# A change to a kernel

A Trainium2 kernel in raw Bass. Each change is traced through the code before it is run; then its result is given, and at the end why.

## The inputs

From the reference program:

~~~python
kernel_name = 'mk_gnn_resnorm_d1_gnn_r16_6e1e0a'
~~~

The reference program's inputs, by name, type and shape:

~~~text
x: float32 [3125, 128]
src: int32 [103125]
dst: int32 [103125]
L0_gnn_Wq1: float32 [128, 512]
L0_gnn_bq1: float32 [512]
L0_gnn_Wk1: float32 [128, 512]
L0_gnn_bk1: float32 [512]
L0_gnn_Wv1: float32 [128, 512]
L0_gnn_bv1: float32 [512]
L0_gnn_Ws1: float32 [128, 512]
L0_gnn_bs1: float32 [512]
L0_gnn_Wq2: float32 [512, 256]
L0_gnn_bq2: float32 [256]
L0_gnn_Wk2: float32 [512, 256]
L0_gnn_bk2: float32 [256]
L0_gnn_Wv2: float32 [512, 256]
L0_gnn_bv2: float32 [256]
L0_gnn_Ws2: float32 [512, 128]
L0_gnn_bs2: float32 [128]
~~~

## The kernel

This version passes the check below. Parts that the changes do not touch are left out, as marked.

~~~python
import math
from contextlib import ExitStack
import concourse.bass as bass
import concourse.mybir as mybir
F32 = mybir.dt.float32
F16 = mybir.dt.float16
BF16 = mybir.dt.bfloat16
I32 = mybir.dt.int32
ALU = mybir.AluOpType
ACT = mybir.ActivationFunctionType
AX = mybir.AxisListType
N = 3125
# ... lines 13 to 39 left out
WD = 6
CB = 150
CA = -(-N // CB)
ROWS = WD * CA
# ... lines 44 to 48 left out
WG = 5
NWP = WG * C
SLOTS = KW * C
# ... lines 52 to 60 left out
LOG_SPLIT = ((0, 112), (112, ROWS))
# ... lines 62 to 66 left out
SCALE = float(C) ** -0.5
# ... lines 68 to 76 left out
def wait(eng, sem, value):
    if not (isinstance(value, int) and value <= 0):
        eng.wait_ge(sem, value)
# ... lines 80 to 90 left out
        ident = sb("ident", [C, C])
        s_seen = ctx.enter_context(nc.semaphore("wait_seen"))
        h_max = sb("h_max", [C, H1, NT, 1])
        with ExitStack() as lay:
            def sb1(name, shape, dt=F32):
                return lay.enter_context(nc.sbuf_tensor(name, shape, dt))
            K_room = sb1("KT1", [C, H1 * 2 * N], F16)
            layer1 = {
                "featT": sb1("xT", [C, 1, N]),
                "K_room": K_room,
                "KT": K_room[:, :].rearrange("c (h a n) -> c h a n", h=H1, a=2),
                "V": sb1("V1", [C, NT, H1, 2, C], F16),
                "v_back": sb1("v_back1", [C, H1 * C]),
                "Wq": sb1("Wq1_sb", [C, 1, H1 * C]),
                "Ws": sb1("Ws1_sb", [C, 1, H1 * C]),
                "bq": sb1("bq1_sb", [C, H1]),
                "bs": sb1("bs1_sb", [TP, H1 * C]),
            }
            done = mask_and_projections(nc, x, src, dst, Wk1, bk1, Wv1, bv1, Wq1, bq1, Ws1, bs1,
                                        ident, layer1, mask_dram)
            attention(nc, 1, H1, 1, layer1, mask_dram, ident, s_seen, done, hT_dram=hT_dram, h_max=h_max)
        with ExitStack() as lay:
            def sb2(name, shape, dt=F32):
                return lay.enter_context(nc.sbuf_tensor(name, shape, dt))
            layer2 = {
                "featT": sb2("hT", [C, H1, N]),
                "KT": sb2("KT2", [C, H2, 2, N], F16),
                "V": sb2("V2", [C, NT, H2, 2, C], F16),
                "v_back": sb2("v_back2", [C, H2 * C]),
                "Wq": sb2("Wq2_sb", [C, H1, H2 * C]),
                "Ws": sb2("Ws2_sb", [C, H1, C]),
                "bq": sb2("bq2_sb", [C, H2]),
            }
            xres = sb2("xres", [TP, NT, C])
            stats = sb2("stats", [TP, NT, 6])
            projections2(nc, x, bs2, xres, Wk2, bk2, Wv2, bv2, Wq2, bq2, Ws2, layer2, hT_dram, h_max, ident)
            attention(nc, 2, H2, H1, layer2, mask_dram, ident, s_seen, xres=xres, y=xres, stats=stats, out=out)
class Scales:
    def __init__(self, nc, sb, sem, layer, H, KC, W, v_row, bias_cols, v_back, abs_w, up, bank, ident):
        self.nc, self.H, self.KC, self.W = nc, H, KC, W
        self.v_row, self.cols = v_row, bias_cols
        self.v_back, self.abs_w, self.bank, self.ident = v_back, abs_w, bank, ident
        self.top = sb(f"feature_max{layer}", [C, KC])
        self.top_b = sb(f"feature_max_b{layer}", [C, KC, C])
        self.abs_rows = sb(f"bias_rows{layer}", [C, 3, H * C])
        self.up = up
        names = ("abs_weights", "feature_bounds", "bounds_summed", "ratio", "root", "scales", "scale_columns", "scaled")
        (self.s_abs, self.s_top, self.s_bound, self.s_ratio, self.s_root, self.s_up, self.s_colp, self.s_scaled) = (
            sem(f"{n}_ready{layer}") for n in names)
    def magnitudes(self, act):
        for i in range(3):
            act.activation(self.abs_w[:, i, :, :], self.W[i][:, :, :], ACT.Abs).then_inc(self.s_abs, 1)
            act.activation(self.abs_rows[:, i, :], self.v_row[:, :] if i == 2 else self.abs_rows[:, i, :], ACT.Abs).then_inc(self.s_abs, 1)
    def root(self, act):
        act.wait_ge(self.s_ratio, 1)
        act.activation(self.up[:, 0, :], self.up[:, 0, :], ACT.Sqrt).then_inc(self.s_root, 1)
    def bounds(self, pe):
        pe.wait_ge(self.s_abs, 6)
        pe.wait_ge(self.s_top, 1)
        for i in range(3):
            for k in range(self.KC):
                last = pe.matmul(self.bank[i][:, 0:self.H * C], self.top_b[:, k, :], self.abs_w[:, i, k, :],
                                 start=k == 0, stop=k == self.KC - 1)
            last.then_inc(self.s_bound, 1)
    def columns(self, pe):
        pe.wait_ge(self.s_up, 1)
        for i in range(2):
            for h in range(self.H):
                n = i * self.H + h
                last = pe.matmul(self.bank[4][:, n:n + 1], self.up[0:1, i, h * C:(h + 1) * C], self.ident[0:1, 0:1],
                                 start=True, stop=True)
        last.then_inc(self.s_colp, 1)
    def largest(self, dve, link, features):
        link(dve.tensor_reduce(self.top[:, :], features, AX.XY, ALU.max, apply_absolute_value=True))
        dve.tensor_copy(self.top_b[:, :, :], self.top[:, :].unsqueeze(2).broadcast_to([C, self.KC, C])
                        ).then_inc(self.s_top, 1)
    def power(self, dve, link, to, of):
        link(dve.tensor_scalar(to.bitcast(I32), of.bitcast(I32), EXPONENT, None, ALU.bitwise_and))
    def inverse(self, dve, link, to, of, sem=None):
        link(dve.tensor_scalar(to.bitcast(I32), of.bitcast(I32), -1, INVERSE, ALU.mult, ALU.add), sem)
# ... lines 171 to 176 stand in the diff
        for i in range(3):
            dve.wait_ge(self.s_bound, i + 1)
            ins = dve.scalar_tensor_tensor(bound[:, i, :], self.bank[i][:, 0:H * C], TINY, bound[:, i, :], ALU.max, ALU.add)
        link(ins)
        self.power(dve, link, up[:, 0, :], bound[:, 0, :])
        self.inverse(dve, link, up[:, 0, :], up[:, 0, :])
        dve.tensor_tensor(up[:, 0, :], bound[:, 1, :], up[:, 0, :], ALU.mult).then_inc(self.s_ratio, 1)
        self.power(dve, link, self.v_back[:, :], bound[:, 2, :])
        self.inverse(dve, link, up[:, 2, :], self.v_back[:, :])
        dve.tensor_scalar(self.v_back[:, :], self.v_back[:, :], 1.0 / (V_UP * P_UP), None, ALU.mult)
        link(dve.tensor_scalar(up[:, 2, :], up[:, 2, :], V_UP, None, ALU.mult))
    def scale_weights(self, dve, link):
        up, H = self.up, self.H
# ... lines 190 to 200 stand in the diff
        for i in range(2):
            b = self.cols[i]
            dve.tensor_tensor(b[:, :], b[:, :], self.bank[4][:, i * H:(i + 1) * H], ALU.mult).then_inc(self.s_scaled, 1)
        self.wait_scaled(dve)
    def wait_weights(self, eng):
        eng.wait_ge(self.s_scaled, 2)
    def wait_rows(self, eng):
        eng.wait_ge(self.s_scaled, 4)
    def wait_scaled(self, eng):
        eng.wait_ge(self.s_scaled, 6)
def mask_and_projections(nc, x, src, dst, Wk, bk, Wv, bv, Wq, bq, Ws, bs,
                         ident, L, mask_dram):
    xT, KT, V = L["featT"], L["KT"], L["V"]
    with ExitStack() as ctx:
        def sb(name, shape, dt=F32):
            return ctx.enter_context(nc.sbuf_tensor(name, shape, dt))
        def sem(name):
            return ctx.enter_context(nc.semaphore(name))
        Wk_sb, Wv_sb = sb("Wk1_sb", [C, 1, H1 * C]), sb("Wv1_sb", [C, 1, H1 * C])
        bk_sb, bv_sb = sb("bk1_sb", [C, H1]), sb("bv1_sb", [C, H1 * C])
        abs_w = sb("abs_w1", [C, 3, 1, H1 * C])
        k_room = L["K_room"][:, :].bitcast(F32)
        xres = k_room[0:TP, 0:NT * C].rearrange("p (t c) -> p t c", c=C)
        up_at = (H1 - 1) * N
        up = k_room[:, up_at:up_at + 3 * H1 * C].rearrange("c (i n) -> c i n", i=3)
        minus = sb("minus_ident", [C, C], F16)
        hot = sb("hot", [C, HOTS, PAIR * WB * KW * (ROWS + CB)], BF16)
        rel = sb("rel", [C, 2, NWP * KW, 2], F16)
        row_iota, col_iota = sb("row_iota", [C, ROWS], F16), sb("col_iota", [C, CB], F16)
        log = sb("log", [ROWS, LOGS, WB * CB])
        zeros = sb("zeros", [1, 512], BF16)
        pick = sb("pick", [96, C], BF16)
        bias_parts = sb("bias_parts", [96, H1 * C], BF16)
        bias_at = up_at + 3 * H1 * C
        bias_left = k_room[0:96, bias_at:bias_at + H1 * C]
        bias_high = [k_room[0:96, bias_at + (2 + i) * 256:bias_at + (3 + i) * 256].bitcast(BF16) for i in range(2, 4)]
        tiny = sb("tiny", [ROWS, 1])
        last_i, last = sb("last_i", [CP, CG], I32), sb("last", [CP, CG])
        first_dst = sb("first_dst", [CP, NWP], F16)
        ones, ones_f = sb("ones", [CP, 1], BF16), sb("ones_f", [C, 1])
        window_dst = sb("window_dst", [C, WG])
        chunk_f, skip = sb("chunk_f", [C, WG]), sb("skip_in_chunk", [C, WG])
        chunk_i, start_i = sb("chunk_i", [C, WG], I32), sb("start_i", [C, WG], I32)
        inside, many = sb("inside", [C, 1]), sb("many", [1, 1], I32)
        def late(t0, n, dt):
            return V[:, t0:t0 + n, :, :, :].rearrange("p t h a c -> p (t h a c)").bitcast(dt)
        below = V[0:CP, 0:7, :, :, :].rearrange("p t h a c -> p (t h a c)").bitcast(BF16)[:, 0:CG * NWP
                                                                   ].rearrange("p (g w) -> p g w", g=CG)
        got = [late(10, 3, I32)[:, 0:WG * SLOTS], late(13, 3, I32)[:, 0:WG * SLOTS]]
        digit = late(16, 3, F32)[:, 0:WG * SLOTS]
        row_v, col_v = late(19, 3, F32)[:, 0:WG * SLOTS], late(22, 3, F32)[:, 0:WG * SLOTS]
        probe = late(7, 2, I32)[:, 0:WG * CE]
        lower = late(0, 2, F32)[:, 0:WG * CE]
        valid = late(3, 3, F32)[:, 0:WG * SLOTS]
        ends_i = hot[0:CP, 1, 0:4 * CG * CE].bitcast(I32).rearrange("p (a n) -> p a n", a=2)
        ends_f = ends_i.bitcast(F32)
        high = hot[0:CP, 2, 0:2 * CG * CE].bitcast(F32)
        listed = rel[:, :, :, :].rearrange("e a n b -> e (a n b)").bitcast(F32)
        row_of, col_of = listed[0:CE, 0:NCH], listed[0:CE, NCH:2 * NCH]
        batch_iota = abs_w[0:CE, 0, 0, 0:WB * ROWS // 2].bitcast(F16)
        base = abs_w[0:CE, 1, 0, 0:NBAT]
        hot_flat = hot[0:CE, :, :].rearrange("e r n -> e (r n)")
        SH = WB * ROWS + CB
        slow_rows = [hot_flat[:, i * SH:i * SH + WB * ROWS] for i in range(2 * SLOW)]
        slow_cols = [hot_flat[:, i * SH + WB * ROWS:(i + 1) * SH] for i in range(2 * SLOW)]
        banks = ctx.enter_context(nc.psum_tensor("mask_banks", [C, 8, 512], F32))
        bank = [banks[:, i, :] for i in range(8)]
        s_last = sem("chunk_ends_loaded")
        s_x, s_wk, s_bias, s_late = (sem(n) for n in ("x_loaded", "weights_loaded", "bias_loaded", "late_loaded"))
        s_ident0, s_ident, s_minus, s_const = (sem(n) for n in ("ident_zeroed", "ident_ready", "minus_ready", "const_ready"))
        s_dve = sem("dve_chain")
        s_xtp, s_xt = sem("xT_in_psum"), sem("xT_ready")
        s_below, s_chunkp, s_chunk = sem("chunks_below_ready"), sem("chunks_counted"), sem("first_chunk_ready")
        s_probe = [sem(f"probe{n}_loaded") for n in range(WG)]
        s_start = sem("start_ready")
        s_got = [[sem(f"window_{end}{n}_loaded") for n in range(WG)] for end in ("dst", "src")]
        s_list, s_lp = sem("edge_values_ready"), sem("edge_values_in_psum")
        s_rel = [sem("row_values_ready"), sem("column_values_ready")]
        s_in, s_inp, s_many = sem("inside_ready"), sem("inside_in_psum"), sem("many_ready")
        s_hot, s_cnt, s_log = sem("hot_ready"), sem("count_in_psum"), sem("logarithm_ready")
        s_stored = [sem(f"mask_stored{i}") for i in range(LOGS)]
        s_pad = sem("value_pad_cleared")
        s_part, s_parts = sem("bias_part_chain"), sem("bias_parts_ready")
        s_up, s_hi = sem("unit_in_psum"), sem("unit_hi_ready")
# ... lines 285 to 289 left out
        scales = Scales(nc, sb, sem, 1, H1, 1, (Wk_sb, L["Wq"], Wv_sb), bv_sb,
                        (bk_sb, L["bq"]), L["v_back"], abs_w, up, [bank[5], bank[6], bank[7], None, bank[6]], ident)
# ... lines 292 to 297 left out
        HALF = PAIR * WB * KW * ROWS
# ... lines 299 to 308 left out
        def row_hot(b, n):
            at = (b % PAIR * WB * KW + n) * ROWS
# ... lines 311 to 314 left out
        def counts(u):
            return banks[0:ROWS, BANKS_PER * u:BANKS_PER * (u + 1), 0:PER_BANK * CB]
# ... lines 317 to 334 left out
        with nc.Block() as block:
            @block.sync
            def _(sp):
# ... lines 338 to 347 left out
                for i, b in enumerate((bk, bq)):
                    sp.dma_start(scales.abs_rows[:, i, :], b.partition_broadcast(C)).then_inc(s_rows, 16)
# ... lines 350 to 365 left out
            def _(act):
# ... lines 367 to 374 left out
                def unit(m, part):
                    psum, *to = unit_parts(m)
                    act.wait_ge((s_up, s_lowp)[part], m + 1)
# ... lines 378 to 380 left out
                    if kind == "K":
                        h = t // NP
                        if h == H1 - 1:
                            act.wait_ge(s_parts, 6)
# ... lines 385 to 395 left out
                scales.magnitudes(act)
                act.wait_ge(s_const, 5)
                for b in range(NBAT):
                    if b in LISTS_AT:
                        column_values(LISTS_AT.index(b) + 1)
                    if b == ROOT_AT:
                        scales.root(act)
                    if b == KV_FROM:
                        scales.wait_scaled(act)
                    logarithm(b)
                    if b in unit_of:
                        unit(unit_of[b], 0)
                    if low_of(b) is not None:
                        unit(low_of(b), 1)
                act.wait_ge(s_late, 32)
                act.wait_ge(s_many, 1)
                is_many = act.value_load(many[0:1, 0:1], min_val=0, max_val=1)
                with act.If(is_many > 0):
                    for i in range(LOGS):
                        act.wait_ge(s_stored[i], LOG_STORED * len(range(i, NBAT, LOGS)))
                    for which, ends in enumerate((dst, src)):
                        act.dma_start(ends_i[:, which, :], ends.rearrange("(p n) -> p n", p=CP)).then_inc(s_ends, 16)
                    stores = mask_dram.rearrange("(n w j) (a b) -> n (j a) w b", w=WB, j=WD, b=CB)
                    def general_store(b, u):
                        act.wait_ge(s_gcnt, b + 1)
                        act.activation(log[:, u, :].rearrange("p (a b) -> p a b", a=BANKS_PER), counts(u), ACT.Ln,
                                       bias=tiny[:, 0:1], scale=math.e).then_inc(s_glog, 1)
                        act.wait_ge(s_glog, b + (PAIRS + 1))
                        for r0, r1 in LOG_SPLIT:
                            act.dma_start(stores[bass.ds(b, 1), r0:r1, :, :].rearrange("n p w b -> (n p) w b"),
                                          log[r0:r1, u, :].rearrange("p (w b) -> p w b", b=CB)).then_inc(s_gstored, 16)
                        act.wait_ge(s_gstored, b * LOG_STORED + LOG_STORED)
                    general_store(0, 0)
                    with act.Fori(0, NBAT // PAIRS) as i:
                        for u in range(PAIRS):
                            general_store(PAIRS * i + (u + 1), (u + 1) % PAIRS)
            @block.gpsimd
            def _(pool):
                pool.iota(first_dst[:, :], [[WD, NWP]], base=-int(MID), channel_multiplier=0,
                          allow_small_or_imprecise_dtypes=True).then_inc(s_const, 1)
                pool.memset(ones[:, :], 1.0).then_inc(s_const, 1)
                pool.iota(window_dst[:, :], [[WD * C, WG]], base=0, channel_multiplier=WD,
                          allow_small_or_imprecise_dtypes=True).then_inc(s_const, 1)
                pool.memset(ident[:, :], 0.0).then_inc(s_ident0, 1)
                pool.wait_ge(s_ident0, 1)
                pool.affine_select(out=ident[:, :], in_=ident[:, :], compare_op=ALU.not_equal, fill=1.0, base=0,
                                   pattern=[[-1, C]], channel_multiplier=1).then_inc(s_ident, 1)
                pool.memset(ones_f[:, :], 1.0).then_inc(s_const, 1)
                pool.memset(tiny[:, :], NO_COUNT).then_inc(s_const, 1)
                pool.iota(row_iota[:, :], [[1, ROWS]], base=0, channel_multiplier=0,
                          allow_small_or_imprecise_dtypes=True).then_inc(s_const, 1)
                pool.iota(col_iota[:, :], [[1, CB]], base=0, channel_multiplier=0,
                          allow_small_or_imprecise_dtypes=True).then_inc(s_const, 1)
                pool.wait_ge(s_chunk, 1)
                def load_probe(n):
                    pool.indirect_dma_start(probe[:, n * CE:(n + 1) * CE], None, dst.rearrange("(c e) -> c e", e=CE),
                                            bass.IndirectOffsetOnAxis(ap=chunk_i[:, n:n + 1], axis=0)).then_inc(s_probe[n], 16)
                def load_slots(n):
                    for which, ends in enumerate((dst, src)):
                        pool.indirect_dma_start(got[which][:, n * SLOTS:(n + 1) * SLOTS], None,
                                                ends.rearrange("(e one) -> e one", one=1),
                                                bass.IndirectOffsetOnAxis(ap=start_i[:, n:n + 1], axis=0)
                                                ).then_inc(s_got[which][n], 16)
                load_probe(0)
                pool.wait_ge(s_chunk, 2)
                load_probe(1)
                pool.wait_ge(s_start, 1)
                load_slots(0)
                for n in range(2, WG):
                    load_probe(n)
                pool.wait_ge(s_start, 2)
                for n in range(1, WG):
                    load_slots(n)
                pool.wait_ge(s_ident, 1)
                pool.tensor_scalar(minus[:, :], ident[:, :], -1.0, None, ALU.mult).then_inc(s_minus, 1)
                pool.wait_ge(scales.s_bound, 3)
                pool.iota(batch_iota, [[1, WB * ROWS]], base=0, channel_multiplier=0,
                          allow_small_or_imprecise_dtypes=True).then_inc(s_const, 1)
                pool.iota(base, [[-WB * ROWS, NBAT]], base=0, channel_multiplier=0,
                          allow_small_or_imprecise_dtypes=True).then_inc(s_const, 1)
                pool.memset(pick[:, :], 0.0).then_inc(s_part, 1)
# ... lines 477 to 482 stand in the diff
                pool.tensor_copy(bias_high[0], bias).then_inc(s_part, 1)
                pool.wait_ge(s_part, 2)
                pool.tensor_copy(bias_parts[0:32, :], bias_high[0][0:32, :]).then_inc(s_parts, 1)
                pool.tensor_tensor(bias_left, bias, bias_high[0], ALU.subtract).then_inc(s_part, 1)
                pool.wait_ge(s_part, 3)
                pool.tensor_copy(bias_high[1], bias_left).then_inc(s_part, 1)
# ... lines 489 to 494 stand in the diff
                def link(ins, sem=None):
                    chain[0] += sem is None
                    ins.then_inc(sem or s_dve, 1)
                    dve.wait_ge(sem or s_dve, chain[0] if sem is None else 1)
                dve.memset(zeros[:, :], 0.0).then_inc(s_log, PAIRS)
                dve.memset(many[:, :], 0).then_inc(s_glog, PAIRS)
                dve.wait_ge(s_last, 16)
                link(dve.tensor_scalar(last[:, :], last_i[:, :], -MID, None, ALU.add))
                dve.wait_ge(s_const, 3)
                def chunks_below(w0, w1, g0, g1):
                    for g in range(g0, g1):
                        dve.tensor_scalar(below[:, g, w0 * C:w1 * C], first_dst[:, w0 * C:w1 * C], last[:, g:g + 1], None,
                                          ALU.is_gt).then_inc(s_below, 1)
                def first_chunks(w0, w1):
                    dve.wait_ge(s_chunkp, w1)
                    link(dve.tensor_scalar(chunk_f[:, w0:w1], chunks_psum(w0)[:, w0:w1], float(NCH - 1), None, ALU.min))
                    dve.tensor_copy(chunk_i[:, w0:w1], chunk_f[:, w0:w1]).then_inc(s_chunk, 1)
                chunks_below(0, 1, 0, CG)
                chunks_below(1, WG, 0, SOON)
                first_chunks(0, 1)
                chunks_below(1, WG, SOON, CG)
                first_chunks(1, WG)
                def first_slots(g0, g1):
                    for n in range(g0, g1):
                        dve.wait_ge(s_probe[n], 16)
                    G = g1 - g0
                    e0, e1 = g0 * CE, g1 * CE
                    link(dve.tensor_tensor(lower[:, e0:e1].rearrange("p (n e) -> p n e", n=G),
                                           probe[:, e0:e1].rearrange("p (n e) -> p n e", n=G),
                                           window_dst[:, g0:g1].unsqueeze(2).broadcast_to([C, G, CE]), ALU.is_lt))
                    link(dve.tensor_reduce(skip[:, g0:g1], lower[:, e0:e1].rearrange("p (n e) -> p n e", n=G), AX.X, ALU.add))
                    link(dve.scalar_tensor_tensor(skip[:, g0:g1], chunk_f[:, g0:g1], float(CE), skip[:, g0:g1], ALU.mult, ALU.add))
                    dve.tensor_scalar(start_i[:, g0:g1], skip[:, g0:g1], float(E - SLOTS), None, ALU.min).then_inc(s_start, 1)
                def slot_values(g0, g1):
                    for n in range(g0, g1):
                        for which in range(2):
                            dve.wait_ge(s_got[which][n], 16)
                    G = g1 - g0
                    a, b = g0 * SLOTS, g1 * SLOTS
                    link(dve.tensor_scalar(digit[:, a:b], got[1][:, a:b], 1.0 / CB, 0.5 / CB - 0.5, ALU.mult, ALU.add))
                    link(dve.tensor_scalar(digit[:, a:b], digit[:, a:b], BIG, BIG, ALU.add, ALU.subtract))
                    row3, dst3 = (v[:, a:b].rearrange("p (n e) -> p n e", n=G) for v in (row_v, got[0]))
                    link(dve.tensor_tensor(row3, dst3, window_dst[:, g0:g1].unsqueeze(2).broadcast_to([C, G, SLOTS]), ALU.subtract))
                    dve.scalar_tensor_tensor(row_v[:, a:b], row_v[:, a:b], float(CA), digit[:, a:b], ALU.mult, ALU.add).then_inc(s_list, 1)
                    dve.scalar_tensor_tensor(col_v[:, a:b], digit[:, a:b], -float(CB), got[1][:, a:b], ALU.mult, ALU.add).then_inc(s_list, 1)
                def row_values(n):
                    dve.wait_ge(s_lp, n + 1)
                    dve.tensor_scalar(window_values(0, n), psum_values(0), -FAR, FAR, ALU.max, ALU.min).then_inc(s_rel[0], 1)
                def hots(d):
                    windows = range(d * PAIR * WB, min((d + 1) * PAIR, NBAT) * WB)
                    for i in range(2):
                        dve.wait_ge(s_rel[i], windows[-1] // C + 1)
                    wait(dve, s_cnt, PAIR * (d - HOTS + 1))
                    n = len(windows) * KW
                    for kind, (iota, width) in enumerate(((row_iota, ROWS), (col_iota, CB))):
                        values = rel[:, kind, windows[0] * KW:windows[0] * KW + n, :]
                        dve.tensor_tensor(
                            hot[:, d % HOTS, kind * HALF:kind * HALF + n * width].rearrange("e (n m two) -> e n m two", n=n, two=2),
                            iota[:, :].rearrange("e (m two) -> e m two", two=2).unsqueeze(1).broadcast_to([C, n, width // 2, 2]),
                            values.unsqueeze(2).broadcast_to([C, n, width // 2, 2]), ALU.is_equal).then_inc(s_hot, 1)
                first_slots(0, 1)
                slot_values(0, 1)
                row_values(0)
                dve.wait_ge(s_const, 7)
                for b in range(NBAT):
                    if b % PAIR == 0:
                        hots(b // PAIR)
                    if b == 0:
                        first_slots(1, WG)
                    if b == LARGEST_AFTER:
                        dve.wait_ge(s_xt, len(x_groups))
                        scales.largest(dve, link, xT[:, :, :].rearrange("c k (t n) -> c k t n", n=TP))
                    if b == LISTS_AFTER:
                        slot_values(1, WG)
                    if b - 1 in LISTS_AT:
                        row_values(LISTS_AT.index(b - 1) + 1)
                    if b == SCALE_AFTER:
                        dve.wait_ge(s_bias, 32)
                        scales.scale_bounds(dve, link)
                    if b == ROOT_AT + 1:
                        scales.scale_weights(dve, link)
# ... lines 576 to 583 stand in the diff
                        dve.tensor_scalar(many[:, :], bank[CHUNK_BANK][0:1, 511:512], float(E), None, ALU.is_lt).then_inc(s_many, 1)
                        dve.memset(V[:, NT - 1, :, :, :], 0.0).then_inc(s_pad, 1)
                def ends_on_partitions(which):
                    for n, (of, g0, g1) in enumerate(e_groups):
                        if of == which:
                            dve.wait_ge(s_ep, n + 1)
                            to = (row_of, col_of)[which].rearrange("e (p g) -> e g p", g=CG)[:, g0:g1, :]
                            dve.tensor_copy(to, bank[EB[n % 2]][0:CE, 0:(g1 - g0) * CP].rearrange("e (g p) -> e g p", p=CP)
                                            ).then_inc(s_e, 1)
                dve.wait_ge(s_many, 1)
                is_many = dve.value_load(many[0:1, 0:1], min_val=0, max_val=1)
                with dve.If(is_many > 0):
                    dve.wait_ge(s_ends, 32)
                    dve.wait_ge(s_cnt, NBAT)
                    dve.wait_ge(s_const, CONSTS)
                    link(dve.tensor_scalar(high, ends_i[:, 1, :], 1.0 / CB, 0.5 / CB - 0.5, ALU.mult, ALU.add))
                    link(dve.tensor_scalar(high, high, BIG, BIG, ALU.add, ALU.subtract))
                    dve.scalar_tensor_tensor(ends_f[:, 0, :], ends_i[:, 0, :], float(CA), high, ALU.mult, ALU.add
                                             ).then_inc(s_ends_list, 1)
                    dve.scalar_tensor_tensor(ends_f[:, 1, :], high, -float(CB), ends_i[:, 1, :], ALU.mult, ALU.add
                                             ).then_inc(s_ends_list, 1)
                    for which in range(2):
                        ends_on_partitions(which)
                    dve.wait_ge(s_e, len(e_groups))
                    def general_hots(b, c, u):
                        for i in range(SLOW):
                            chunk = c * SLOW + i
                            dve.tensor_scalar(slow_rows[u * SLOW + i], batch_iota, row_of[:, bass.ds(chunk, 1)],
                                              base[:, bass.ds(b, 1)], ALU.subtract, ALU.is_equal)
                            ins = dve.tensor_scalar(slow_cols[u * SLOW + i], col_iota[0:CE, :], col_of[:, bass.ds(chunk, 1)],
                                                    None, ALU.is_equal)
                        ins.then_inc(s_ghot, 1)
                    with dve.Fori(0, NBAT) as b:
                        general_hots(b, 0, 0)
                        with dve.Fori(0, NCH // SLOW // 2) as c:
                            for u in range(2):
                                dve.wait_ge(s_gfree, b * (NCH // SLOW) + (2 * c + u + 1))
                                general_hots(b, 2 * c + u + 1, 1 - u)
                        dve.wait_ge(s_gfree, b * (NCH // SLOW) + NCH // SLOW)
            @block.tensor
            def _(pe):
                pe.wait_ge(s_const, 3)
                for n in range(WG):
                    pe.wait_ge(s_below, CG if n == 0 else 2 * CG)
                    for g in range(CG):
                        last_mm = pe.matmul(chunks_psum(n)[:, n:n + 1], below[:, g, n * C:(n + 1) * C], ones[:, :],
                                            start=g == 0, stop=g == CG - 1)
                    last_mm.then_inc(s_chunkp, 1)
                def list_transposes(n):
                    pe.wait_ge(s_list, 2 if n == 0 else 4)
                    for i in range(2):
                        wait(pe, s_rel[i], n)
                    if n > 0:
                        pe.wait_ge(scales.s_ratio, 1)
                    for i, values in enumerate((row_v, col_v)):
                        for k in range(KW):
                            ins = pe.transpose(bank[LIST_BANKS[i]][:, k * C:(k + 1) * C],
                                               values[:, n * SLOTS + k * C:n * SLOTS + (k + 1) * C], ident[:, :])
                    ins.then_inc(s_lp, 1)
                def unit(m):
                    wait(pe, s_lo, m - UNIT_BANKS + 1)
                    psum = unit_bank(m)
                    kind, t = order[m]
                    if kind == "K":
                        h, (a, b) = t // NP, PIECES[t % NP]
                        ins = pe.matmul(psum[:, 0:b - a], Wk_sb[:, 0, h * C:(h + 1) * C], xT[:, 0, a:b], start=True, stop=True,
                                        skip_group_check=True)
                    else:
                        r = width_of(t)
                        pe.wait_ge(s_parts, 6)
                        pe.matmul(psum[0:r, :], xT[:, 0, t * C:t * C + r], Wv_sb[:, 0, :], start=True, stop=False,
                                  skip_group_check=True)
                        ins = pe.matmul(psum[0:r, :], pick[:, 0:r], bias_parts[:, :], start=False, stop=True,
                                        skip_group_check=True)
                    ins.then_inc(s_up, 1)
                def unit_low(m):
                    psum, hi, _ = unit_parts(m)
                    pe.wait_ge(s_hi, m + 1)
                    kind, t = order[m]
                    r = C if kind == "K" else width_of(t)
# ... lines 664 to 674 left out
                for b in range(NBAT):
# ... lines 676 to 685 left out
                    if b == BOUNDS_AT:
                        pe.wait_ge(s_xt, len(x_groups))
                        scales.bounds(pe)
                    if b == ROOT_AT + 2:
                        scales.columns(pe)
# ... lines 691 to 695 left out
                    if b == KV_FROM:
                        scales.wait_weights(pe)
# ... lines 698 to 706 left out
                with pe.If(is_many > 0):
# ... lines 708 to 717 left out
                    def general_batch(b, u):
                        pe.wait_ge(s_glog, b + 1)
                        for j in range(BANKS_PER):
                            pe.matmul(counts(u)[:, j, :], zeros[:, 0:ROWS], zeros[:, 0:PER_BANK * CB], start=True, stop=False, skip_group_check=True)
                        CS = NCH // SLOW
                        def chunks(c, half):
                            pe.wait_ge(s_ghot, b * CS + (c + 1))
                            for i in range(SLOW):
                                for j in range(WB):
                                    ins = pe.matmul(window_counts(u, j, ROWS), slow_rows[half * SLOW + i][:, j * ROWS:(j + 1) * ROWS],
# ... lines 728 to 733 left out
                        for j in range(BANKS_PER):
                            ins = pe.matmul(counts(u)[:, j, 0:1], zeros[:, 0:ROWS], zeros[:, 0:1], start=False, stop=True,
# ... lines 736 to 741 left out
    return range(s_last.num, scales.s_scaled.num + 1)
def projections2(nc, x, bs2, xres, Wk, bk, Wv, bv, Wq, bq, Ws, L, hT_dram, h_max, ident):
    hT, KT, V = L["featT"], L["KT"], L["V"]
    with ExitStack() as ctx:
# ... lines 746 to 751 left out
        up = sb("scale_up2", [C, 3, H2 * C])
# ... lines 753 to 763 left out
        scales = Scales(nc, sb, sem, 2, H2, H1, (Wk_sb, L["Wq"], Wv_sb), bv_sb,
                        (bk_sb, L["bq"]), L["v_back"], abs_w, up, bank, ident)
        with nc.Block() as block:
            @block.sync
            def _(sp):
# ... lines 769 to 771 left out
                for i, b in enumerate((bk, bq)):
                    sp.dma_start(scales.abs_rows[:, i, :], b.partition_broadcast(C)).then_inc(s_rows, 16)
# ... lines 774 to 780 left out
            def _(act):
# ... lines 782 to 787 left out
                scales.magnitudes(act)
                scales.root(act)
                scales.wait_scaled(act)
# ... lines 791 to 808 left out
            def _(dve):
                chain = [0]
                def link(ins, sem=None):
                    chain[0] += sem is None
                    ins.then_inc(sem or s_dve, 1)
                    dve.wait_ge(sem or s_dve, chain[0] if sem is None else 1)
                link(dve.memset(V[:, NT - 1, :, :, :], 0.0))
                scales.largest(dve, link, h_max[:, :, :, :])
                dve.wait_ge(s_bias, 32)
                scales.scale(dve, link)
# ... lines 819 to 840 left out
            def _(pe):
                scales.bounds(pe)
                scales.columns(pe)
                scales.wait_weights(pe)
# ... lines 845 to 861 left out
def attention(nc, layer, H, KC, L, mask_dram, ident, s_seen, done=(), hT_dram=None, h_max=None, xres=None, y=None, stats=None, out=None):
    featT, KT, V, v_back, Wq, Ws, bq = (L[n] for n in ("featT", "KT", "V", "v_back", "Wq", "Ws", "bq"))
    W = H * C if layer == 1 else C
    with ExitStack() as ctx:
# ... lines 866 to 945 left out
        with nc.Block() as block:
# ... lines 947 to 1007 left out
            def _(pool):
# ... lines 1009 to 1022 left out
                def finish(t, h):
# ... lines 1024 to 1026 left out
                    pool.tensor_tensor(o, o, v_back[0:TP, h * C:(h + 1) * C], ALU.mult).then_inc(s_back, 1)
                    pool.wait_ge(s_w2, s + 1)
                    pool.wait_ge(s_back, s + 1).then_inc(s_seen, 1)
                    pool.tensor_scalar(o, o, weight[:, h % 2:h % 2 + 1], None, ALU.mult).then_inc(s_wtd, 1)
# ... lines 1031 to 1130 left out
            def _(dve):
                def clear_mask(t, p):
# ... lines 1133 to 1139 left out
                    dve.scalar_tensor_tensor(piece, piece, STEEP, piece, ALU.mult, ALU.min).then_inc(s_cleared, 1)
# ... lines 1141 to 1163 left out
                def weights(s, h, k):
# ... lines 1165 to 1167 left out
                    if k == 2:
                        dve.wait_ge(s_steps, 3 * s + 1)
                        dve.tensor_scalar(denom[:, :], all_total[:, :], (1.0 if layer == 1 else float(H2)) / P_UP,
                                          EPS_DENOM, ALU.mult, ALU.add).then_inc(s_steps, 1)
# ... lines 1172 to 1174 left out
                    if k == 4:
                        dve.wait_ge(s_steps, 3 * s + 3)
                        wait(dve, s_wtd, s - 1)
                        dve.tensor_scalar(weight[:, h % 2:h % 2 + 1], neg_max[:, h % 2:h % 2 + 1], NO_EDGE, inv[:, 0:1],
                                          ALU.is_lt, ALU.mult).then_inc(s_w2, 1)
# ... lines 1180 to 1200 left out
                def normed_rows(t):
                    g = next(n for n, (a, b) in enumerate(NORM_GROUPS) if a <= t < b)
                    dve.wait_ge(s_inv, g + 1)
                    dve.tensor_scalar(y[:, t, :], y[:, t, :], moments[:, t, 0:1], dev[:, t:t + 1],
                                      ALU.subtract, ALU.mult).then_inc(s_normed, 1)
# ... lines 1206 to 1375 left out
~~~

## The check

Each version is built for the chip and then run in the instruction-level simulator with its race detector on. The run must end, and the outputs must be finite and agree with the reference within bounds. A version can fail by a data race, a semaphore race, a deadlock, NaN or inf, wrong values, a read of memory that it has not written, or a refusal by the build. The simulator fills memory that was never written with NaN and refuses most reads of bytes that still belong to an earlier tile. The race detector takes semaphore waits and drains, with what follows from them, as order. Queue order serves between TensorE's matmuls and transposes, except in the row-tile case below; on another engine it does not order a compute instruction's write after an earlier compute instruction's read, whatever the distance. It also counts as data races, when nothing orders them, two engines on one PSUM bank and 32-partition quadrant, reads included; two matmuls from different row tiles of one tiling mode into one bank and quadrant; and two Pool instructions in which different Q7 cores both read or both write the same 16 partitions, the cores being counted from each operand's start partition. A wait on an engine's compute instruction covers its earlier compute instructions. Most reads of SBUF or PSUM bytes last written under another tensor's name are refused, padding included.

## Change 1, to the kernel above

~~~diff
--- before.py
+++ after.py
@@ -171,6 +171,7 @@
     def scale(self, dve, link):
         self.scale_bounds(dve, link)
         self.scale_weights(dve, link)
+        self.multiply_weights(dve)
         self.scale_columns(dve, link)
     def scale_bounds(self, dve, link):
         up, bound, H = self.up, self.abs_rows, self.H
@@ -190,11 +191,14 @@
         dve.wait_ge(self.s_root, 1)
         self.power(dve, link, up[:, 0, :], up[:, 0, :])
         self.inverse(dve, link, up[:, 1, :], up[:, 0, :], self.s_up)
+    def multiply_weights(self, eng):
+        up, H = self.up, self.H
+        eng.wait_ge(self.s_up, 1)
         for i in (0, 2, 1):
             w = self.W[i]
             factor = up[:, i, :].unsqueeze(1).broadcast_to([C, self.KC, H * C])
-            dve.tensor_tensor(w[:, :, :], w[:, :, :], factor, ALU.mult).then_inc(self.s_scaled, 1)
-        dve.tensor_tensor(self.v_row[:, :], self.v_row[:, :], up[:, 2, :], ALU.mult).then_inc(self.s_scaled, 1)
+            eng.tensor_tensor(w[:, :, :], w[:, :, :], factor, ALU.mult).then_inc(self.s_scaled, 1)
+        eng.tensor_tensor(self.v_row[:, :], self.v_row[:, :], up[:, 2, :], ALU.mult).then_inc(self.s_scaled, 1)
     def scale_columns(self, dve, link):
         H = self.H
         dve.wait_ge(self.s_colp, 1)
@@ -477,6 +481,8 @@
                 pool.wait_ge(s_part, 1)
                 for i in range(3):
                     pool.memset(pick[32 * i:32 * i + 1, :], 1.0).then_inc(s_parts, 1)
+                pool.wait_ge(s_parts, 3)
+                scales.multiply_weights(pool)
                 scales.wait_rows(pool)
                 pool.wait_ge(s_parts, 3)
                 bias = bv_sb[0:96, :]
@@ -489,6 +495,12 @@
                 pool.wait_ge(s_part, 4)
                 pool.tensor_copy(bias_parts[32:64, :], bias_high[1][32:64, :]).then_inc(s_parts, 1)
                 pool.tensor_tensor(bias_parts[64:96, :], bias_left[64:96, :], bias_high[1][64:96, :], ALU.subtract).then_inc(s_parts, 1)
+                pool.wait_ge(s_parts, 6)
+                pool.wait_ge(s_list, 4)
+                pool.tensor_scalar(valid, row_v, float(ROWS), None, ALU.is_lt).then_inc(s_part, 1)
+                pool.tensor_scalar(digit, row_v, 0.0, None, ALU.is_ge).then_inc(s_part, 1)
+                pool.wait_ge(s_part, 6)
+                pool.tensor_tensor(valid, valid, digit, ALU.mult).then_inc(s_part, 1)
             @block.vector
             def _(dve):
                 chain = [0]
@@ -576,8 +588,7 @@
                     if b == ROOT_AT + 5:
                         scales.scale_columns(dve, link)
                     if b == CHECK_AFTER:
-                        link(dve.tensor_scalar(valid, row_v, float(ROWS), None, ALU.is_lt))
-                        link(dve.scalar_tensor_tensor(valid, row_v, 0.0, valid, ALU.is_ge, ALU.mult))
+                        dve.wait_ge(s_part, 7)
                         dve.tensor_reduce(inside[:, :], valid, AX.X, ALU.add).then_inc(s_in, 1)
                     if b == CHECK_AFTER + 4:
                         dve.wait_ge(s_inp, 1)
~~~

### Trace

1. The hunks, in order.
 - `scale` (layer 2 path): adds `self.multiply_weights(dve)` between `scale_weights` and `scale_columns`.
 - `scale_weights` is split. The products on `W[0]`, `W[2]`, `W[1]` and `v_row` become `multiply_weights(eng)`, with a new `eng.wait_ge(self.s_up, 1)`. They keep their four increments of `s_scaled`.
 - Pool, layer 1: adds `wait_ge(s_parts, 3)` and `scales.multiply_weights(pool)` before `scales.wait_rows(pool)`.
 - Pool tail: waits on `s_parts` 6 and `s_list` 4, then writes `valid` and `digit` (views of `V`) from `row_v`, and takes `s_part` to 7.
 - DVE at `CHECK_AFTER`: two linked writes of `valid` become `dve.wait_ge(s_part, 7)`.

2. Layer 2 first. `scale` runs bounds, weights, products and columns, all on DVE. `scale_weights` ends with `self.inverse(..., self.s_up)`, whose `link` already waits `s_up` 1, so the new wait repeats it. `s_scaled` goes 1, 2, 3, 4 from the products, then 5, 6 from `scale_columns`, all on one engine in the former order. Layer 2 is unchanged in effect.

3. Operands of the products on Pool in layer 1. `W[i]`, `up` and `v_row` are SBUF tensors or views of SBUF, and all start at partition 0. PSUM is not touched, as the Trainium skill's GPSIMD page requires. `up[:, 2, :]` was finished by the `link(... V_UP ...)` in `scale_bounds`. `up[:, 0, :]` was finished by the linked `power`, and `up[:, 1, :]` is the instruction that raises `s_up`. Pool's wait for `s_up` 1 therefore covers all three factors.

4. Could ACT still be reading `W` or `v_row` in `magnitudes`? PE's `bounds` waits `s_abs` 6. DVE waits `s_bound` 3, raises `s_ratio`, then ACT raises `s_root`, then DVE raises `s_up`. Pool's write stands behind that whole chain, so this closes.

5. Who raises `s_scaled` in layer 1 now? Pool raises it four times: `W[0]`, `W[2]`, `W[1]`, `v_row`. DVE raises it twice in `scale_columns`, on `b[:, :]` for `i` = 0, 1. Before the change all six came from DVE in one program order, so value 2 meant the first two weights and value 4 meant `v_row`. The question is whether DVE's two can arrive among Pool's four.

6. What holds DVE back? At `ROOT_AT + 1` it calls `scale_weights`, which ends at the linked `s_up`. It no longer does the products. At `ROOT_AT + 5` it calls `scale_columns`, whose gate is `dve.wait_ge(self.s_colp, 1)`. `s_colp` comes from PE's `columns`, whose gate is `pe.wait_ge(self.s_up, 1)`; it reads `up` and `ident`. Neither gate names Pool or `s_scaled`. Both Pool's products and DVE's column products hang from the same `s_up` increment and are otherwise parallel.

7. Could other DVE work between those batches order them? `hots(b // PAIR)` waits `s_rel` and `s_cnt` for `PAIR * (d - HOTS + 1)`, which are row and column values and matmul counts of earlier batches. `row_values` waits `s_lp`. On PE the printed waits that depend on Pool's later work are `wait_weights` at `KV_FROM` and `s_parts` 6 in `V` units. `hot[0:CP, 2, ...]` shows `HOTS` is at least 3, so the DVE loop runs ahead of PE by whole groups. The value of `KV_FROM` and some PE lines are left out. Even if DVE waited on PE's pass through `wait_weights`, that would only show a total of 2 in `s_scaled`, not Pool's third and fourth increments.

8. Values by hand. After `s_up`, Pool does four products over `H1 * C` columns, while PE does `2 * H1` tiny matmuls and DVE two products of `H1` columns. Suppose Pool has finished `W[0]` only (1) when DVE adds its two (3). By count alone, `wait_weights`, `wait_ge(s_scaled, 2)`, would then be satisfied with one weight done. With Pool at 0 and DVE at 2, it would by count be satisfied with unscaled `Wk_sb`, though whether PE can be at that wait by then rests on `KV_FROM` and the PE lines left out. Next, `wait_rows(pool)`, `wait_ge(s_scaled, 4)`, can be met by Pool's four or by Pool's two plus DVE's two.
 In the second case Pool goes on to `bias = bv_sb[0:96, :]` and `pool.tensor_copy(bias_high[0], bias)` without a wait that covers the `v_row` product. `v_row` is `bv_sb`, so that read has lost its proof. The skill's GPSIMD page says completion gates only what waits on the semaphore and that Pool's queue order is no barrier between cores. The wait at 4 is the only wait between these two.

9. Does the wait at 6 remain sound? `wait_scaled` needs all six, and only six exist. ACT's wait at `KV_FROM` and DVE's at the end of `scale_columns` are unambiguous. The wait at 4 is ambiguous.

10. Deadlock? Pool waits `s_parts` 3, which its own memsets give, then `s_up`. Pool already depended on `s_scaled` 4 at that place, which lay behind `s_up`. DVE's wait for `s_scaled` 6 needs Pool's four, which need only `s_up`. No cycle is seen here.

11. Pool tail counts. `s_part` is 1 (pick), 2 (`bias_high[0]`), 3 (`bias_left`), 4 (`bias_high[1]`), then 5, 6 and 7. The wait for 6 covers both comparisons and 7 covers the product. `s_list` is 2 after the first window and 4 after `slot_values(1, WG)`, so `row_v` and the last reader of `digit` are done. The two comparisons equal the removed pair, since the product of 0/1 flags is the same.

12. Tail against `V` units: `valid` covers tiles 3 to 5 and `digit` tiles 16 to 18 of `V`. PE's `V` units are released at `s_parts` 6, the same point at which Pool goes on to write them. Which waits ACT makes before storing `V` tiles is partly in lines left out, so no finding is taken from it.

13. Weighing. The wait at 4 on Pool can be met by different sets of increments, because the increments of `scale_columns` are ordered after `s_up` and not after Pool's products. That is a property of the order graph on every schedule, whichever engine is faster in one run. A data race on `bv_sb` is its consequence and may be named instead. The forecast is that the semaphore race on `s_scaled` is reported first.

Verdict before the run: it fails with a semaphore race (chance of passing: 6 in 100).

### Result

The version failed with a semaphore race.

~~~text
SemaphoreRace: DVE (I-1209) increments semaphore 170:scaled_ready1 from 4 to 5 and is not ordered after Pool (I-1039)'s wait for it >= 4, which can be met by Pool (I-1034) (incremented it to 1), Pool (I-1035) (incremented it to 2), Pool (I-1036) (incremented it to 3), Pool (I-1037) (incremented it to 4) and also by Pool (I-1034) (incremented it to 1), Pool (I-1035) (incremented it to 2), Pool (I-1036) (incremented it to 3) and this update: on hardware the wait may pass after either.
~~~

## Trying a fix

Steps 8 and 13 found it: I-1209 is the first column product of `scale_columns`, and I-1039 is Pool's `wait_rows` for 4, counting I-1034 to I-1037. A repair must order DVE's increments after Pool's four.

~~~diff
--- before.py
+++ after.py
@@ -202,4 +202,5 @@
     def scale_columns(self, dve, link):
         H = self.H
+        self.wait_rows(dve)
         dve.wait_ge(self.s_colp, 1)
         for i in range(2):
~~~

Before DVE's column products only four increments exist, so its new wait for 4 means all of Pool's products, and increments 5 and 6 follow everything the waits at 2 and 4 count. Pool's products need only `s_up` and its own memsets, so no cycle appears; in layer 2 DVE meets its own four. The remaining risk is a hidden fault where the new writes of `valid` and `digit` meet unprinted stores into `V`. Chance of passing: 80 in 100.

The patched version passed the check.

The run confirms that the added wait cures the race, and that the new stores into `V`, the forecast's named risk, draw no report; it was not run on a chip. The forecast's "need only `s_up` and its own memsets" is false: `pool.wait_ge(scales.s_bound, 3)` also stands earlier in Pool's queue. Given up is the overlap of the column products with Pool's products. A separate semaphore for the columns, which `wait_scaled` would then have to await as well, would keep it, so the forecast's "must order DVE's increments after Pool's four" is too strict; that repair was not run.

## Why change 1 failed

The rule behind the message is this: an increment that could stand in for one that a wait counts must be ordered after the wait, or after the increments that it counts. Before the change, DVE's single queue gave that order.

Harm on a chip is unclear for the named pair: the `v_row` product and `bias` both start at partition 0, so each Q7 core reads its own writes. Whether PE's wait for 2 is a victim as well rests on the value of `KV_FROM` and on PE lines that are not printed.

The trace in hindsight. The forecast was right. Step 6 decided it: the gate in `scale_columns` was `s_colp`, which gives no order against Pool's products.

Step 8 says "The wait at 4 is the only wait between these two". False: `pool.wait_ge(s_parts, 3)` stands there too, though it does not cover the `v_row` product. Step 8 offers Pool's two plus DVE's two; the message names three plus one. Its warning about order between cores does not bite here, since both operands start at partition 0.

Step 10's "which need only `s_up`" is false too: `pool.wait_ge(s_start, 2)`, `pool.wait_ge(scales.s_bound, 3)` and the wait for `s_parts` 3 also stand before the products in Pool's queue.

Steps 7 and 12 met left-out lines and drew no finding from them. The patched version's pass, in the simulator, settles step 12's doubt about `V`, though the waits that order those stores are not all printed.

To carry over. When some increments of a shared counting semaphore move to another engine, check for each wait that every increment it does not count, but that could stand in for one it counts, is ordered after the wait or after the increments it counts, here by making DVE wait for 4 before it adds the fifth.
